# A change to a kernel

A Trainium2 kernel in Tile for eight cores. Each change is traced through the code before it is run; then its result is given, and at the end why.

## The inputs

From the reference program:

~~~python
kernel_name = 'mk_prb_d1_jaxref_r8_8cc22e'
~~~

The reference program's inputs, by name, type and shape, before any split over the cores:

~~~text
L0_attn_x: bfloat16 [32, 256, 128]
L0_attn_Wq: bfloat16 [128, 128]
L0_attn_Wk: bfloat16 [128, 128]
L0_attn_Wv: bfloat16 [128, 256]
L0_attn_Wg: bfloat16 [128, 256]
L0_attn_Wgk: bfloat16 [128, 4]
L0_attn_bgk: bfloat16 [4]
L0_attn_Wo: bfloat16 [256, 128]
L0_attn_gnorm_w: bfloat16 [64]
L0_ffn_gate_w: bfloat16 [128, 8]
L0_ffn_w1: bfloat16 [8, 128, 512]
L0_ffn_b1: bfloat16 [8, 512]
L0_ffn_w2: bfloat16 [8, 512, 128]
L0_ffn_b2: bfloat16 [8, 128]
~~~

## The kernel

This version passes the check below.

~~~python
import ml_dtypes
import numpy as np
from concourse import mybir, bass
from concourse.libnrt import (TRN2_NUM_CORES_PER_NODE, PhysicalAddress,
                              get_dma_mask_from_physical, logical_to_physical_core_id)
from concourse.kernels.custom_comms.operand import DstId, remote_transfer
BF = mybir.dt.bfloat16
F16 = mybir.dt.float16
F32 = mybir.dt.float32
I32 = mybir.dt.int32
U16 = mybir.dt.uint16
ACTF = mybir.ActivationFunctionType
ALU = mybir.AluOpType
AX = mybir.AxisListType
ENG = mybir.EngineType
NB = 4
NJ = 8
CAP = 192
NSLOT = 8 * CAP
BIG = 1e30
GROUPS = [(0, 4), (4, 8)]
ORDER = """
wu.0 wu.3 wu.2 wu.4 bn.2 wu.5 bn.1 ag.2 bn.4 xr.0 bn.6 bn.3 wu.1 ag.1 bn.0 xt.0:A bn.5 xr.1 ag.0 bn.7 ag.4
wu.6 ag.3 ag.7 ag.5 ln.0 ag.6 s16 xt.1:V cg ln.1 le.0 gh le.1 wu.7 nmr.0 gh2 xn.0:A xn.2:P wu.8 nmr.1 xn.3:V
lg xn.5:V xn.7:A xn.4:P xn.1:V tn.1 xn.6:V cc tn.0 ch xe.1:A tn.3 c5:V ch1 tn.2 xe.0:A vp.1 xe.3:V xe.2:A gk.0
ch2 qp.0 ve.1:A z.0 w0:P vp.0 ch3 z2.0 gk.1 ch5 kp.0 ge.0 ch4 qe.0 z.1 qp.1 ve.0:V vp.3 gf.0 ke.0:A rk z2.1
gg.0 ve.3:V kp.1 gm.1.1:P ge.1 qe.1 dec.0.1 ke.1:V gm.1.0:P gf.1 deb.0.2 D.0.1 gg.1 wo:V gm.2.1:P w1 dec.2.1
sl D.0.2 w2 sl1 dec.3.1 gm.2.0:P w3 D.2.1 sl2 mk:V fv dec.1.0 sl3 gm.3.0:P D.3.1 dec.2.2 c0 ra sc.0.1 ra2
D.1.0 mk1:P c1 ra1 dec.3.0 rc:P bq deb.0.0 D.2.2 gm.3.1:P dm.1.0:V D.3.0 iv c4 c2 dm.2.2:P D.0.0 dec.3.2 i0
sc.1.1 dm.3.0:P D.3.2 dec.1.2 P.0.2 ir wu.9 D.1.2 P.0.3 dec.2.0 dm.3.2:P dec.1.1 D.2.0 i1 dm.1.2:P sc.1.0
D.1.1 fm wu.10 dm.2.0:V ga.1 gp.1 fi gp.0 P.1.1 if vp.2 P.1.2 hp.4.0 ve.2:A ga.0 hp.6.0 P.1.0 gl.4.0 sc.2.0
P.1.3 hu.7.1 P.2.0 o.1 P.2.1 hu.0.1 ov.1:V gb.0.1.0 sc.3.1 gb.0.1.1 P.3.3 gb.7.1.1 sq.1:P sc.0.0 gl.6.0 P.3.2
hp.2.0 gb.7.1.0 P.0.0 hp.0.0 gl.2.0 P.0.1 ms.1 hu.3.1 gl.0.0 sc.3.0 rq.1 gb.3.1.1 hu.2.1 rr.1 P.3.1 o.0
gb.3.1.0 gb.2.1.0 P.3.0 hu.1.1 gb.2.1.1 hu.3.0 hu.1.0 ov.0:V gb.1.1.1 o.3 gb.1.0.1 rb.1 gb.1.0.0 sq.0:P ov.3:V
gb.1.1.0 hu.5.1 yd.0 gb.3.0.0 on.1 gb.5.1.1 hu.5.0 gb.5.1.0 ms.0 sq.3:V yd.1 gb.3.0.1 rq.0 gb.5.0.1 ms.3 rr.0
hu.4.1 ye.0:V gb.5.0.0 hu.6.1 gb.4.1.0 hu.7.0 rq.3 yd.2 gb.6.1.0 gb.6.1.1 sc.2.1 gb.7.0.1 yd.3 rr.3 gb.7.0.0
P.2.2 gb.4.1.1 rb.0 ye.1:V si.0 yd.6 P.2.3 yd.4 on.0 yg.0.1 o.2 yd.5 ov.2:V si.1 yd.7 yg.0.0 ye.2:A og.0:V
rb.3 og.1:V ye.3:A wx.0 sq.2:V gp.2 yg.1.0 w.0 on.3 si.2 ms.2 wx.1 gp.3 rq.2 we.0:A w.1 si.3 wx.2 rr.2 yt.0
we.1:A yt.1 em.0.1 wx.3 em.0.0 em.1.0 em.1.1 yg.1.1 og.3:V rb.2 w.3 on.2 we.3:A yt.3 og.2:V yt.2 em.3.0 w.2
em.3.1 we.2:A em.2.0 em.2.1
"""
def input_shard_spec():
    return {"L0_attn_x": (("core_a", "core_b", "hbm"), None, None)}
def _routes(node):
    table = {}
    for lg in range(TRN2_NUM_CORES_PER_NODE):
        ps = logical_to_physical_core_id(lg, node, trn_type="TRN2")
        p0 = logical_to_physical_core_id(lg - lg % 8, node, trn_type="TRN2")
        table[ps] = (lg % 8, p0, get_dma_mask_from_physical(ps, p0))
    return table
def _bf_consts():
    i = np.arange(128)
    u, t = i[:, None], i[None, :]
    parts = {
        "ident": np.eye(128),
        "cm": np.eye(128) - 1.0 / 128.0,
        "lt": (u < t) * 1.0,
        "gt": (u > t) * 1.0,
        "le": (u <= t) * 1.0,
        "nle": (u <= t) * -1.0,
        "bigi": -BIG * np.eye(128),
        "blk": ((u // 64) == (t // 64)) / 64.0,
        "sel16": ((u % 16) == (t % 16)) * 1.0,
        "ec": (i[:, None] == 0) * CAP * np.tile(np.arange(8), 8)[None, :],
    }
    off, cols = {}, []
    n = 0
    for k, v in parts.items():
        off[k] = (n, v.shape[1])
        n += v.shape[1]
        cols.append(v)
    return np.concatenate(cols, 1).astype(ml_dtypes.bfloat16), off
def _f_consts():
    p = np.arange(128)[:, None]
    jj = np.arange(8)[None, :]
    e = np.arange(8)
    parts = {
        "tok": 256.0 * (jj // 2) + 2 * p + (jj % 2),
        "tie": np.tile(8.0 - e, 8)[None, :].repeat(128, 0),
        "q16": np.arange(16)[None, :].repeat(128, 0),
        "c96": 16.0 * np.arange(96)[None, :].repeat(128, 0),
        "g8": (p // 16 == np.arange(8)[None, :]) * 1.0,
    }
    off, cols = {}, []
    n = 0
    for k, v in parts.items():
        off[k] = (n, v.shape[1])
        n += v.shape[1]
        cols.append(v.astype(np.float32))
    return np.ascontiguousarray(np.concatenate(cols, 1).astype(np.float32)), off
def kernel(tc, ins, outs):
    nc = tc.nc
    out = outs[0]
    x = ins["L0_attn_x"]
    bf_np, bf_off = _bf_consts()
    f_np, f_off = _f_consts()
    bf_tab = nc.inline_tensor(bf_np, name="bf_tab")
    NA = 384
    f_tab = nc.inline_tensor(f_np, name="f_tab")
    V, S, P, T = nc.vector, nc.scalar, nc.gpsimd, nc.tensor
    mm = nc.tensor.matmul
    with tc.sbuf_pool(name="sb", bufs=1) as sb, \
            tc.psum_pool(name="ps", bufs=2) as pp, \
            tc.manual_schedule(engines={ENG.PE, ENG.Activation, ENG.DVE, ENG.Pool}):
        def ps(shape, dt, name):
            return pp.tile(shape, dt, name=name, tag="ps", bufs=8)
        def sbt(shape, dt, name):
            return sb.tile(shape, dt, name=name)
        def bc(ap, n):
            return ap.unsqueeze(2).to_broadcast([128, ap.shape[1], n])
        xt = sbt([128, NB, 2, 128], BF, "xt")
        cb = sbt([128, bf_np.shape[1]], BF, "cb")
        cf = sbt([128, f_np.shape[1]], F32, "cf")
        def C(k):
            o, n = bf_off[k]
            return cb[:, o:o + n]
        def CF(k):
            o, n = f_off[k]
            return cf[:, o:o + n]
        def ldx(eng, b):
            eng.dma_start(out=xt[:, b], in_=x[b].rearrange("(p j) d -> p j d", j=2))
        gw = sbt([128, 8], BF, "gw")
        wq = sbt([128, 128], BF, "wq")
        wk_ = sbt([128, 128], BF, "wk_")
        wv = sbt([128, 256], BF, "wv")
        wg = sbt([128, 256], BF, "wg")
        wgk = sbt([128, 4], BF, "wgk")
        wo = sbt([128, 2, 128], BF, "wo")
        bgk = sbt([128, 4], F32, "bgk")
        gn = sbt([128, 1], F32, "gn")
        b1p = sbt([128, 512], BF, "b1p")
        b2p = sbt([128, 128], BF, "b2p")
        b1c = sbt([128, 8, 4], BF, "b1c")
        b1f = sbt([128, 8, 4], F32, "b1f")
        w1 = sbt([128, 8, 512], BF, "w1")
        w2 = sbt([128, 8, 4, 128], BF, "w2")
        ones = sbt([128, 128], BF, "ones")
        epsc = sbt([128, 1], F32, "epsc")
        aq = sbt([128, NJ, 128], F16, "aq")
        sel16 = sbt([128, 128], F16, "sel16")
        P.memset(epsc[:], 1e-5)
        wz = sbt([128, 512], BF, "wz")
        V.memset(wz[:], 0.0)
        V.memset(b1p[:], 0.0)
        V.memset(b2p[:], 0.0)
        P.memset(ones[:], 1.0)
        V.memset(aq[:], 0.0)
        xv = x.rearrange("b (p j) d -> p b (j d)", j=2)
        xtv = xt[:].rearrange("p b j d -> p b (j d)")
        nc.sync.dma_start(out=xtv[:, 0:2], in_=xv[:, 0:2])
        S.dma_start(out=xtv[:, 2:4], in_=xv[:, 2:4])
        nc.sync.dma_start(out=cb[:, 0:NA], in_=bf_tab[:, 0:NA])
        S.dma_start(out=wgk[:], in_=ins["L0_attn_Wgk"][:, :])
        S.preload_act_table_set("natural_log_exp_and_others")
        P.dma_start(out=bgk[:], in_=ins["L0_attn_bgk"][:].partition_broadcast(128))
        nc.sync.dma_start(out=wq[:], in_=ins["L0_attn_Wq"][:, :])
        nc.sync.dma_start(out=wk_[:], in_=ins["L0_attn_Wk"][:, :])
        nc.sync.dma_start(out=cb[:, NA:], in_=bf_tab[:, NA:])
        nc.sync.dma_start(out=wv[:], in_=ins["L0_attn_Wv"][:, :])
        P.dma_start(out=gw[:], in_=ins["L0_ffn_gate_w"][:, :])
        for hh in range(2):
            P.dma_start(out=gn[64 * hh:64 * hh + 64, :],
                              in_=ins["L0_attn_gnorm_w"].rearrange("(p o) -> p o", o=1))
        nc.sync.dma_start(out=cf[:], in_=f_tab[:, :])
        nc.sync.dma_start(out=wg[:], in_=ins["L0_attn_Wg"][:, :])
        nc.sync.dma_start(out=b1c[:], in_=ins["L0_ffn_b1"].rearrange("e (f c) -> f e c", c=4))
        nc.sync.dma_start(out=wo[:], in_=ins["L0_attn_Wo"].rearrange("(c p) d -> p c d", p=128))
        nc.sync.dma_start(out=b1p[0:8, :], in_=ins["L0_ffn_b1"][:, :])
        nc.sync.dma_start(out=b2p[0:8, :], in_=ins["L0_ffn_b2"][:, :])
        for q in range(2):
            s = slice(4 * q, 4 * q + 4)
            nc.sync.dma_start(out=w1[:, s], in_=ins["L0_ffn_w1"][s].rearrange("e d f -> d e f"))
            nc.sync.dma_start(out=w2[:, s], in_=ins["L0_ffn_w2"][s].rearrange("e (p c) d -> p e c d", c=4))
        recv = sbt([128, 8, NB, 256], BF, "recv")
        xn = sbt([128, NJ, 128], BF, "xn")
        xnT = sbt([128, NB, 256], BF, "xnT")
        xnf = xnT[:].rearrange("p a b -> p (a b)")
        xT = sbt([128, NJ, 128], BF, "xT")
        st = sbt([128, NJ, 6], F32, "st")
        mv = sbt([128, NJ, 2], F32, "mv")
        rstd = sbt([128, NJ], F32, "rstd")
        lnv = sbt([128, NJ], F32, "lnv")
        nmr = sbt([128, NJ], F32, "nmr")
        ghi = sbt([128, 8], BF, "ghi")
        glo = sbt([128, 8], BF, "glo")
        gb = sbt([128, NB, 2, 4], BF, "gb")
        gm = sbt([128, NB, 2, 4, 128], BF, "gm")
        qT = sbt([128, 1024], BF, "qT")
        kT = sbt([128, 1024], BF, "kT")
        v = sbt([128, 8, 256], BF, "v")
        dd = sbt([128, NB, 3, 4, 128], BF, "dd")
        pm = sbt([128, NB, 4, 384], BF, "pm")
        osv = sbt([128, NB, 2, 256], BF, "osv")
        sq = sbt([128, NB, 2, 256], BF, "sq")
        rs = sbt([128, NB, 2, 2, 2], BF, "rs")
        rl = sbt([128, NB, 8], F32, "rl")
        nhalf = sbt([128, 8], F32, "nhalf")
        mk0 = sbt([128, NJ, 8], F32, "mk0")
        wsb = sbt([128, NB, 2, 128], F32, "wsb")
        mk = sbt([128, NJ, 8], BF, "mk")
        mb = sbt([128, 512], F32, "mb")
        fvb = sbt([128, 1], BF, "fvb")
        flag = sbt([128, 1], I32, "flag")
        hF = sbt([128, 4, 512], BF, "hF")
        P.memset(nhalf[:], -0.5)
        lm = sbt([128, NJ, 8], F32, "lm")
        sc = sbt([128, NJ, 8], F32, "sc")
        mx = sbt([128, NJ], F32, "mx")
        m2 = sbt([128, NJ], F32, "m2")
        oh = sbt([128, NJ, 8], BF, "oh")
        ohf = oh[:].rearrange("p a b -> p (a b)")
        lim = sbt([128, NJ], F32, "lim")
        rke = sbt([128, NJ, 8], F32, "rke")
        pos = sbt([128, NJ], F32, "pos")
        ovf = sbt([128, NJ], F32, "ovf")
        posi = sbt([128, NJ], I32, "posi")
        pq = sbt([128, NJ], I32, "pq")
        pc = sbt([128, NJ], F16, "pc")
        c16 = sbt([128, 96, NJ], F16, "c16")
        bq = sbt([128, 96, NJ], F16, "bq")
        inv0 = sbt([128, 96], F16, "inv0")
        inv = sbt([128, 96], U16, "inv")
        xsT = sbt([128, NSLOT], BF, "xsT")
        ssum = sbt([128, NJ], F32, "ssum")
        ew = sbt([128, NJ], F32, "ew")
        b2T = sbt([128, 8], F32, "b2T")
        wos = sbt([128, 2, 128], BF, "wos")
        pg = sbt([128, NJ, 8], F16, "pg")
        hT = sbt([128, 8, 4, CAP], BF, "hT")
        sg = sbt([128, NB, 2, 256], BF, "sg")
        groups = GROUPS
        ytg = [sbt([128, (hi - lo) * CAP + 2], BF, f"yT{lo}") for lo, hi in groups]
        cmg = sbt([128, 2, 66], U16, "cmg")
        off16 = sbt([128, 2 * 64], F16, "off16")
        yg = [[sbt([128, 520], BF, f"yg{g}{hf}") for hf in range(2)] for g in range(len(groups))]
        P.memset(cmg[:], 0)
        P.memset(off16[:], 0.0)
        for g, (lo, hi) in enumerate(groups):
            P.memset(off16[0:16, 64 * g:64 * g + 64], float(1 - lo * CAP))
            P.memset(ytg[g][:, 0:1], 0.0)
            P.memset(ytg[g][:, (hi - lo) * CAP + 1:(hi - lo) * CAP + 2], 0.0)
        bank = {}
        VP = {"P": P, "V": V, "": V}
        def evac(eng, out, in_):
            (S.copy if eng == "A" else V.tensor_copy)(out=out, in_=in_)
        def f_wu(eng, i):
            if i == 0:
                bank["wu"] = ps([128, 512], F32, "wu")
            mm(bank["wu"][:], lhsT=wz[:, 0:128], rhs=wz[:], start=True, stop=True)
        def f_bn(eng, jj):
            V.bn_stats(out=st[:, jj, :], in_=xt[:, jj // 2, jj % 2, :])
        def f_ag(eng, jj):
            V.bn_aggr(out=mv[:, jj, :], in_=st[:, jj, :])
        def f_ln(eng, q):
            js = slice(4 * q, 4 * q + 4)
            S.activation(out=lnv[:, js], in_=mv[:, js, 1], func=ACTF.Ln, bias=epsc[:])
        def f_le(eng, q):
            js = slice(4 * q, 4 * q + 4)
            S.activation(out=rstd[:, js], in_=lnv[:, js], func=ACTF.Exp, scale=-0.5)
        def f_nmr(eng, q):
            js = slice(4 * q, 4 * q + 4)
            V.scalar_tensor_tensor(out=nmr[:, js], in0=mv[:, js, 0], scalar=-1.0, in1=rstd[:, js],
                                   op0=ALU.mult, op1=ALU.mult)
        def f_xn(eng, jj):
            xin = xt[:, jj // 2, jj % 2, :]
            if eng == "A":
                S.activation(out=xn[:, jj, :], in_=xin, func=ACTF.Identity,
                             scale=rstd[:, jj:jj + 1], bias=nmr[:, jj:jj + 1])
            else:
                {"P": P, "V": V}[eng].tensor_scalar(out=xn[:, jj, :], in0=xin, scalar1=rstd[:, jj:jj + 1],
                                                    scalar2=nmr[:, jj:jj + 1], op0=ALU.mult, op1=ALU.add)
        def f_tn(eng, b):
            bank["xnp", b] = t = ps([128, 2, 128], BF, "xnp")
            for j in range(2):
                T.transpose(out=t[:, j, :], in_=xn[:, 2 * b + j, :], identity=C("ident"))
        def f_xe(eng, b):
            evac(eng, xnT[:, b, :].rearrange("d (p j) -> d j p", j=2), bank["xnp", b][:])
        zt = [sbt([128, 4, 4], F32, f"z{q}") for q in range(2)]
        zb = [sbt([128, 16], F32, f"za{q}") for q in range(2)]
        def f_gk(eng, q):
            bank["gk", q] = t = ps([128, 4, 4], F32, "gk")
            for i in range(4):
                tt = 4 * q + i
                mm(t[:, i, :], lhsT=xnf[:, 128 * tt:128 * tt + 128], rhs=wgk[:], start=True, stop=True)
        def f_z(eng, q):
            V.tensor_tensor(out=zt[q][:], in0=bank["gk", q][:], in1=bgk[:].unsqueeze(1).to_broadcast([128, 4, 4]),
                            op=ALU.add)
        def f_z2(eng, q):
            zf = zt[q][:].rearrange("p a b -> p (a b)")
            V.scalar_tensor_tensor(out=zb[q][:], in0=zf, scalar=-1.0, in1=zf, op0=ALU.mult, op1=ALU.min)
        def f_ge(eng, q):
            S.activation(out=zb[q][:], in_=zb[q][:], func=ACTF.Exp)
        def f_gf(eng, q):
            S.activation(out=zb[q][:], in_=zb[q][:], func=ACTF.Ln, bias=1.0)
        def f_gg(eng, q):
            V.scalar_tensor_tensor(out=gb[:, 2 * q:2 * q + 2].rearrange("p b t h -> p (b t h)"),
                                   in0=zt[q][:].rearrange("p a h -> p (a h)"), scalar=0.0, in1=zb[q][:],
                                   op0=ALU.min, op1=ALU.subtract)
        def f_gm(eng, b, t):
            if eng == "P":
                P.affine_select(out=gm[:, b, t], in_=bc(gb[:, b, t], 128), pattern=[[0, 4], [1, 128]],
                                compare_op=ALU.is_ge, fill=0.0, base=0, channel_multiplier=-1)
            else:
                V.tensor_tensor(out=gm[:, b, t], in0=C("le").unsqueeze(1).to_broadcast([128, 4, 128]),
                                in1=bc(gb[:, b, t], 128), op=ALU.mult)
        def cum(t, b, tile, start):
            for h in range(4):
                mm(t[:, h, :], lhsT=gb[:, b, tile, h:h + 1].to_broadcast([128, 128]), rhs=C("le"),
                   start=start and h == 0, stop=h == 3, skip_group_check=True)
        def gts(t):
            mm(t[:], lhsT=C("bigi"), rhs=C("gt").unsqueeze(1).to_broadcast([128, 4, 128]), start=True, stop=False,
               skip_group_check=True)
        def f_dec(eng, b, i):
            bank["d", b, i] = t = ps([128, 4, 128], F32, "d")
            if i == 1:
                mm(t[:], lhsT=C("gt"), rhs=bc(gb[:, b, 0], 128), start=True, stop=False, skip_group_check=True)
                cum(t, b, 1, False)
            else:
                mm(t[:], lhsT=C("gt"), rhs=gm[:, b, i // 2], start=True, stop=True)
        def f_dek(eng, b, i):
            bank["d", b, i] = t = ps([128, 4, 128], F32, "d")
            gts(t)
            mm(t[:], lhsT=C("gt"), rhs=gm[:, b, i // 2], start=False, stop=True, skip_group_check=True)
        def f_deb(eng, b, i):
            bank["d", b, i] = t = ps([128, 4, 128], F32, "d")
            gts(t)
            mm(t[:], lhsT=C("nle"), rhs=bc(gb[:, b, i // 2], 128), start=False, stop=False, skip_group_check=True)
            cum(t, b, i // 2, False)
        def f_D(eng, b, i):
            S.activation(out=dd[:, b, i], in_=bank["d", b, i][:], func=ACTF.Exp, scale=1.0 / 16.0)
        def f_dm(eng, b, i):
            if eng == "P":
                P.affine_select(out=dd[:, b, i], in_=dd[:, b, i], pattern=[[0, 4], [1, 128]],
                                compare_op=ALU.is_ge, fill=0.0, base=0, channel_multiplier=-1)
            else:
                V.tensor_tensor(out=dd[:, b, i], in0=dd[:, b, i],
                                in1=C("le").unsqueeze(1).to_broadcast([128, 4, 128]), op=ALU.mult)
        def f_qp(eng, q):
            bank["q", q] = t = ps([128, 512], F32, "q")
            mm(t[:], lhsT=wq[:], rhs=xnf[:, 512 * q:512 * q + 512], start=True, stop=True)
        def f_qe(eng, q):
            S.activation(out=qT[:, 512 * q:512 * q + 512], in_=bank["q", q][:], func=ACTF.Copy,
                         scale=float(32 ** -0.5))
        def f_kp(eng, q):
            bank["k", q] = t = ps([128, 512], F32, "k")
            mm(t[:], lhsT=wk_[:], rhs=xnf[:, 512 * q:512 * q + 512], start=True, stop=True)
        def f_ke(eng, q):
            evac(eng, kT[:, 512 * q:512 * q + 512], bank["k", q][:])
        def f_vp(eng, b):
            bank["v", b] = t = ps([128, 2, 256], F32, "v")
            for i in range(2):
                tt = 2 * b + i
                mm(t[:, i, :], lhsT=xnf[:, 128 * tt:128 * tt + 128], rhs=wv[:], start=True, stop=True)
        def f_ve(eng, b):
            evac(eng, v[:, 2 * b:2 * b + 2, :], bank["v", b][:])
        def f_sc(eng, b, pr):
            t0, t1 = 256 * b, 256 * b + 128
            ts = [ps([128, 384], F32, "a") for _ in range(2)]
            for c0, kk, n in ((0, t0, 256), (256, t1, 128)):
                for i in range(2):
                    hp = slice(64 * pr + 32 * i, 64 * pr + 32 * i + 32)
                    mm(ts[i][:, c0:c0 + n], lhsT=kT[hp, kk:kk + 128], rhs=qT[hp, kk:kk + n], start=True, stop=True)
            for i in range(2):
                bank["a", b, 2 * pr + i] = ts[i]
        def f_P(eng, b, h):
            V.tensor_tensor(out=pm[:, b, h].rearrange("s (i t) -> s i t", i=3),
                            in0=bank["a", b, h][:].rearrange("s (i t) -> s i t", i=3), in1=dd[:, b, :, h, :],
                            op=ALU.mult)
        def f_o(eng, b):
            bank["o", b] = t = ps([128, 2, 256], F32, "o")
            for pr in range(2):
                for h in (2 * pr, 2 * pr + 1):
                    m = 64 * (h % 2)
                    mm(t[m:m + 64, pr, :], lhsT=v[:, 2 * b, 64 * h:64 * h + 64], rhs=pm[:, b, h, 0:256],
                       start=True, stop=False, skip_group_check=True)
                for h in (2 * pr, 2 * pr + 1):
                    m = 64 * (h % 2)
                    mm(t[m:m + 64, pr, 128:256], lhsT=v[:, 2 * b + 1, 64 * h:64 * h + 64],
                       rhs=pm[:, b, h, 256:384], start=False, stop=True, skip_group_check=True)
        def f_ov(eng, b):
            evac(eng, osv[:, b], bank["o", b][:])
        def f_sq(eng, b):
            if eng == "A":
                S.activation(out=sq[:, b], in_=osv[:, b], func=ACTF.Square)
            else:
                VP[eng].tensor_tensor(out=sq[:, b], in0=osv[:, b], in1=osv[:, b], op=ALU.mult)
        def f_ms(eng, b):
            bank["m", b] = t = ps([128, 2, 2, 2], F32, "m")
            for i in range(2):
                for c in range(2):
                    mm(t[:, i, c, :], lhsT=sq[:, b, c, 128 * i:128 * i + 128], rhs=C("blk")[:, 0:128:64],
                       start=True, stop=True)
        def f_rq(eng, b):
            V.tensor_scalar(out=rl[:, b], in0=bank["m", b][:].rearrange("p a b c -> p (a b c)"), scalar1=1e-5,
                            scalar2=None, op0=ALU.add)
        def f_rr(eng, b):
            P.tensor_tensor(out=rs[:, b].rearrange("p a b c -> p (a b c)"), in0=rl[:, b], in1=nhalf[:], op=ALU.pow)
        def f_rl(eng, b):
            S.activation(out=rl[:, b], in_=bank["m", b][:].rearrange("p a b c -> p (a b c)"), func=ACTF.Ln,
                         bias=epsc[:])
        def f_ra_(eng, b):
            S.activation(out=rs[:, b].rearrange("p a b c -> p (a b c)"), in_=rl[:, b], func=ACTF.Exp, scale=-0.5)
        def f_rb(eng, b):
            bank["r", b] = t = ps([128, 2, 256], F32, "r")
            for j in range(2):
                for c in range(2):
                    for i in range(2):
                        mm(t[64 * i:64 * i + 64, c, 128 * j:128 * j + 128],
                           lhsT=rs[:, b, j, c, i:i + 1].to_broadcast([128, 64]), rhs=C("ident"), start=True, stop=True)
        def f_on(eng, b):
            V.tensor_tensor(out=osv[:, b], in0=osv[:, b], in1=bank["r", b][:], op=ALU.mult)
        def f_xr(eng, q):
            bank["xr", q] = t = ps([128, 4, 128], BF, "xr")
            for i in range(4):
                jj = 4 * q + i
                T.transpose(out=t[:, i, :], in_=xt[:, jj // 2, jj % 2, :], identity=C("ident"))
        def f_xt(eng, q):
            evac(eng, xT[:, 4 * q:4 * q + 4, :], bank["xr", q][:])
        def f_cg(eng):
            bank["cg"] = t = ps([128, 8], F32, "cg")
            mm(t[:], lhsT=C("cm"), rhs=gw[:], start=True, stop=True)
        def f_gh(eng):
            V.tensor_copy(out=ghi[:], in_=bank["cg"][:])
        def f_gh2(eng):
            V.tensor_tensor(out=glo[:], in0=bank["cg"][:], in1=ghi[:], op=ALU.subtract)
        def f_lg(eng):
            bank["lg"] = t = ps([128, NJ, 8], F32, "lg")
            for jj in range(NJ):
                mm(t[:, jj, :], lhsT=xT[:, jj, :], rhs=ghi[:], start=True, stop=False)
                mm(t[:, jj, :], lhsT=xT[:, jj, :], rhs=glo[:], start=False, stop=True)
        def f_ch(eng):
            V.tensor_reduce(out=mx[:], in_=bank["lg"][:], axis=AX.X, op=ALU.max)
        def f_ch1(eng):
            V.tensor_tensor(out=lm[:], in0=bank["lg"][:], in1=bc(mx[:], 8), op=ALU.subtract)
        def f_ch2(eng):
            V.scalar_tensor_tensor(out=sc[:].rearrange("p a b -> p (a b)"), in0=lm[:].rearrange("p a b -> p (a b)"),
                                   scalar=0.0, in1=CF("tie"), op0=ALU.is_equal, op1=ALU.mult)
        def f_ch3(eng):
            V.tensor_reduce(out=m2[:], in_=sc[:], axis=AX.X, op=ALU.max)
        def f_ch4(eng):
            V.tensor_tensor(out=oh[:], in0=sc[:], in1=bc(m2[:], 8), op=ALU.is_equal)
        def f_ch5(eng):
            V.tensor_scalar(out=lim[:], in0=m2[:], scalar1=float(-CAP), scalar2=float(9 * CAP), op0=ALU.mult,
                            op1=ALU.add)
        def f_rk(eng):
            bank["rk"] = t = ps([128, NJ * 8], F32, "rk")
            mm(t[:], lhsT=C("lt"), rhs=ohf, start=True, stop=False, skip_group_check=True)
            for k in range(1, NJ):
                mm(t[:, 8 * k:], lhsT=ones[:], rhs=ohf[:, 0:64 - 8 * k], start=False, stop=False,
                   skip_group_check=True)
            mm(t[:], lhsT=ones[:], rhs=C("ec"), start=False, stop=True, skip_group_check=True)
        def f_sl(eng):
            V.tensor_tensor(out=rke[:], in0=bank["rk"][:].rearrange("p (a b) -> p a b", b=8), in1=oh[:], op=ALU.mult)
        def f_sl1(eng):
            V.tensor_reduce(out=pos[:], in_=rke[:], axis=AX.X, op=ALU.add)
        def f_sl2(eng):
            V.tensor_tensor(out=ovf[:], in0=pos[:], in1=lim[:], op=ALU.is_ge)
        def f_sl3(eng):
            V.scalar_tensor_tensor(out=posi[:], in0=ovf[:], scalar=4096.0, in1=pos[:], op0=ALU.mult, op1=ALU.add)
        aqs = aq[:, :, 0:16]
        def f_ra(eng):
            V.tensor_scalar(out=pq[:], in0=posi[:], scalar1=15, scalar2=None, op0=ALU.bitwise_and)
        def f_ra1(eng):
            V.tensor_tensor(out=pc[:], in0=posi[:], in1=pq[:], op=ALU.subtract)
        def f_ra2(eng):
            VP[eng].tensor_tensor(out=aqs, in0=CF("q16").unsqueeze(1).to_broadcast([128, NJ, 16]), in1=bc(pq[:], 16),
                                  op=ALU.is_equal)
        def f_cc(eng):
            P.tensor_copy(out=c16[:], in_=CF("c96").unsqueeze(2).to_broadcast([128, 96, NJ]))
        def f_s16(eng):
            P.tensor_copy(out=sel16[:], in_=C("sel16"))
        def f_bq(eng):
            V.tensor_tensor(out=bq[:], in0=c16[:], in1=pc[:].unsqueeze(1).to_broadcast([128, 96, NJ]),
                            op=ALU.is_equal)
        def f_rc(eng):
            VP[eng].tensor_tensor(out=aqs, in0=aqs, in1=bc(CF("tok"), 16), op=ALU.mult)
        def f_iv(eng):
            bank["iv"] = t = ps([128, 96], F32, "iv")
            for jj in range(NJ):
                mm(t[:], lhsT=aq[:, jj, :], rhs=bq[:, :, jj], start=(jj == 0), stop=(jj == NJ - 1))
        def f_i0(eng):
            V.tensor_copy(out=inv0[:], in_=bank["iv"][:])
        def f_ir(eng):
            bank["ir"] = t = ps([128, 96], F32, "ir")
            mm(t[:], lhsT=sel16[:], rhs=inv0[:], start=True, stop=True)
        def f_i1(eng):
            V.tensor_copy(out=inv[:], in_=bank["ir"][:])
        def f_ga(eng, q):
            P.indirect_copy(xsT[:, 768 * q:768 * q + 768], xnf, inv[:, 48 * q:48 * q + 48], True)
        def f_w0(eng):
            VP[eng].tensor_tensor(out=lm[:], in0=lm[:], in1=bc(rstd[:], 8), op=ALU.mult)
        def f_w1(eng):
            S.activation(out=lm[:], in_=lm[:], func=ACTF.Exp)
        def f_w2(eng):
            V.tensor_reduce(out=ssum[:], in_=lm[:], axis=AX.X, op=ALU.add)
        def f_w3(eng):
            V.reciprocal(out=ew[:], in_=ssum[:])
        def f_wo(eng):
            VP[eng].tensor_scalar(out=wos[:], in0=wo[:], scalar1=gn[:], scalar2=None, op0=ALU.mult)
        def f_mk(eng):
            VP[eng].tensor_tensor(out=mk0[:], in0=oh[:], in1=bc(ew[:], 8), op=ALU.mult)
        def f_mk1(eng):
            VP[eng].tensor_tensor(out=mk[:], in0=mk0[:], in1=bc(ovf[:], 8), op=ALU.mult)
        def f_fv(eng):
            V.tensor_reduce(out=fvb[:], in_=ovf[:], axis=AX.X, op=ALU.max)
        def f_fm(eng):
            bank["F0"] = t = ps([128, 512], F32, "F0")
            mm(t[:, 0:1], lhsT=ones[:], rhs=fvb[:], start=True, stop=True)
        def f_fi(eng):
            V.tensor_scalar(out=flag[:], in0=bank["F0"][:, 0:1], scalar1=1.0, scalar2=None, op0=ALU.min)
        def f_if(eng):
            n = nc.values_load(flag[0:1, 0:1], min_val=0, max_val=1,
                               skip_runtime_bounds_check_because="the flag is min(count, 1)")
            h_ps, y_ps = bank["F0"], ps([128, 512], F32, "F1")
            with tc.If(n > 0, preferred_fallthrough_block=False):
                with tc.For_i(0, 8) as e:
                    for hf in range(2):
                        for k in range(4):
                            mm(y_ps[:, 128 * k:128 * k + 128],
                               lhsT=mk[:, 4 * hf + k, bass.ds(e, 1)].to_broadcast([128, 128]), rhs=C("ident"),
                               start=True, stop=True)
                        V.tensor_copy(out=mb[:], in_=y_ps[:])
                        for c in range(4):
                            mm(h_ps[:], lhsT=w1[:, bass.ds(e, 1), :].rearrange("d o (f c) -> d (o c) f", c=4)[:, c, :],
                               rhs=xnf[:, 512 * hf:512 * hf + 512], start=True, stop=True)
                            S.activation(out=hF[:, c, :], in_=h_ps[:], func=ACTF.Gelu,
                                         bias=b1f[:, bass.ds(e, 1), c:c + 1].rearrange("p o c -> p (o c)"))
                        for c in range(4):
                            mm(y_ps[:], lhsT=w2[:, bass.ds(e, 1), c, :].rearrange("p o d -> p (o d)"), rhs=hF[:, c, :],
                               start=(c == 0), stop=(c == 3))
                        mbv = mb[:].rearrange("d (k t) -> d k t", k=4)
                        for bb in range(2):
                            V.scalar_tensor_tensor(
                                out=mbv[:, 2 * bb:2 * bb + 2, :],
                                in0=y_ps[:].rearrange("d (b p j) -> d b j p", b=2, j=2)[:, bb], scalar=b2T[:, bass.ds(e, 1)],
                                in1=mbv[:, 2 * bb:2 * bb + 2, :], op0=ALU.add, op1=ALU.mult)
                        V.tensor_tensor(out=xT[:, 4 * hf:4 * hf + 4, :], in0=xT[:, 4 * hf:4 * hf + 4, :], in1=mbv,
                                        op=ALU.add)
            S.preload_act_table_set("gelu_and_others")
        def f_c0(eng):
            VP[eng].tensor_tensor(out=pg[:], in0=CF("g8").unsqueeze(1).to_broadcast([128, NJ, 8]),
                                  in1=bc(posi[:], 8), op=ALU.mult)
        def f_c1(eng):
            bank["cm"] = t = ps([128, 192], F32, "cm")
            tg = t[:, 0:128].rearrange("p (g s) -> p g s", g=2)
            for g in range(2):
                mm(tg[:, g, :], lhsT=sel16[:], rhs=pg[:].rearrange("p a b -> p (a b)"), start=(g == 0), stop=False,
                   skip_group_check=True)
            mm(t[:, 0:128], lhsT=sel16[:], rhs=off16[:], start=False, stop=True, skip_group_check=True)
            mm(t[:, 128:136], lhsT=b2p[:], rhs=C("ident")[:, 0:8], start=True, stop=True, skip_group_check=True)
        def f_c2(eng):
            V.tensor_scalar(out=cmg[:, :, 0:64], in0=bank["cm"][:, 0:128].rearrange("p (g s) -> p g s", g=2),
                            scalar1=0.0, scalar2=float(4 * CAP + 1), op0=ALU.max, op1=ALU.min)
        def f_c4(eng):
            V.tensor_copy(out=b2T[:], in_=bank["cm"][:, 128:136])
        def f_c5(eng):
            VP[eng].tensor_copy(out=b1f[:], in_=b1c[:])
        def f_hp(eng, e, q, bias=True):
            bank["h", e, q] = t = ps([128, 2, 256], F32, "h")
            for i in range(2):
                c = 2 * q + i
                if bias:
                    mm(t[:, i, 0:CAP], lhsT=b1p[:].rearrange("r (f c) -> r c f", c=4)[:, c, :],
                       rhs=C("ident")[:, e:e + 1].to_broadcast([128, CAP]), start=True, stop=False)
                mm(t[:, i, 0:CAP], lhsT=w1[:, e, :].rearrange("d (f c) -> d c f", c=4)[:, c, :],
                   rhs=xsT[:, CAP * e:CAP * e + CAP], start=not bias, stop=True)
        def f_hu(eng, e, q):
            f_hp(eng, e, q, False)
        def f_gl(eng, e, q):
            S.activation(out=hT[:, e, 2 * q:2 * q + 2, :], in_=bank["h", e, q][:, :, 0:CAP], func=ACTF.Gelu)
        def f_gb(eng, e, q, i):
            c = 2 * q + i
            S.activation(out=hT[:, e, c, :], in_=bank["h", e, q][:, i, 0:CAP], func=ACTF.Gelu, bias=b1f[:, e, c:c + 1])
        def f_yd(eng, e):
            if e % 2 == 0:
                bank["y", e // 2] = ps([128, 2, CAP], F32, "y")
            y = bank["y", e // 2][:, e % 2, :]
            mm(y, lhsT=b2p[:], rhs=C("ident")[:, e:e + 1].to_broadcast([128, CAP]), start=True, stop=False)
            for c in range(4):
                mm(y, lhsT=w2[:, e, c, :], rhs=hT[:, e, c, :], start=False, stop=(c == 3))
        def f_ye(eng, p):
            g, r = p // 2, 1 + 2 * CAP * (p % 2)
            evac(eng, ytg[g][:, r:r + 2 * CAP], bank["y", p][:].rearrange("p a b -> p (a b)"))
        def f_yg(eng, g, hf):
            P.indirect_copy(yg[g][hf][:, 0:516], ytg[g][:], cmg[:, g, 32 * hf:32 * hf + 33], True)
        def f_gp(eng, b):
            bank["g", b] = t = ps([128, 2, 256], F32, "g")
            for c in range(2):
                mm(t[:, c, :], lhsT=wg[:, 128 * c:128 * c + 128], rhs=xnT[:, b, :], start=True, stop=True)
        def f_si(eng, b):
            S.activation(out=sg[:, b], in_=bank["g", b][:], func=ACTF.Silu)
        def f_og(eng, b):
            VP[eng].tensor_tensor(out=osv[:, b], in0=osv[:, b], in1=sg[:, b], op=ALU.mult)
        def f_wx(eng, b):
            bank["w", b] = t = ps([128, 2, 128], F32, "w")
            for j in range(2):
                mm(t[:, j, :], lhsT=xT[:, 2 * b + j, :], rhs=C("ident"), start=(j == 0), stop=False,
                   skip_group_check=True)
        def f_w(eng, b):
            for j in range(2):
                for c in range(2):
                    mm(bank["w", b][:, j, :], lhsT=osv[:, b, c, :].rearrange("f (p j) -> f j p", j=2)[:, j, :],
                       rhs=wos[:, c, :], start=False, stop=(c == 1), skip_group_check=True)
        def f_yt(eng, b):
            bank["yt", b] = t = ps([128, 2, 128], F32, "yt")
            n = len(groups)
            for j in range(2):
                o = 256 * (b % 2) + 128 * j
                for g in range(n):
                    mm(t[:, j, :], lhsT=yg[g][b // 2][:, o:o + 128], rhs=C("ident"), start=(g == 0), stop=(g == n - 1))
        def f_we(eng, b):
            evac(eng, wsb[:, b], bank["w", b][:])
        def f_em(eng, b, j):
            jj = 2 * b + j
            V.scalar_tensor_tensor(out=recv[:, 0, b, 128 * j:128 * j + 128], in0=bank["yt", b][:, j, :],
                                   scalar=ew[:, jj:jj + 1], in1=wsb[:, b, j, :], op0=ALU.mult, op1=ALU.add)
        ops = {k[2:]: fn for k, fn in locals().items() if k.startswith("f_") and callable(fn)}
        for item in ORDER.split():
            name, _, eng = item.partition(":")
            parts = name.split(".")
            ops[parts[0]](eng, *[int(i) for i in parts[1:]])
        same = _routes(0) == _routes(1)
        ov = out.rearrange("(r b) (p j) d -> b p r (j d)", b=NB, j=2)
        seq = sorted(range(NB), key=lambda b: max(ORDER.find(f"em.{b}.{j}") for j in range(2)))
        with tc.collective(replica_groups=[list(range(8))], shared_outs=[recv[:, 1:8]], sems=NB) as cc:
            for arm in tc.SwitchCoreId([ENG.Pool, ENG.SP], n=TRN2_NUM_CORES_PER_NODE if same else 512):
                rt = _routes(arm.node_id_4 & 1)
                rank, p0, mask = rt[arm.pa.phys]
                if rank == 0:
                    cc.wait_entry_barrier(synchronizes=[recv[:, 1:8, bb] for bb in range(NB)])
                    tot = sum(bin(m).count("1") for (r, p, m) in rt.values() if p == arm.pa.phys and r != 0)
                    for b in seq:
                        nc.sync.dma_start(out=ov[b, :, 0], in_=recv[:, 0, b])
                        cc.wait_inc(cc.sems[b], tot, acquire=[recv[:, 1:8, b]])
                        nc.sync.dma_start(out=ov[b, :, 1:8], in_=recv[:, 1:8, b])
                else:
                    pa = PhysicalAddress.from_phys(p0)
                    for b in seq:
                        cc.remote_dma_fused([remote_transfer(
                            dst_ids=[DstId(rid=pa.rid, pnc=pa.pnc)], dma_engine_mask=mask,
                            remote_sem=cc.sems[b].sem, src=recv[:, 0, b], dst=recv[:, rank, b])])
~~~

## The check

Each version is built for the chip and then run in the instruction-level simulator with its race detector on. The run must end, and the outputs must be finite and agree with the reference within bounds. A version can fail by a data race, a semaphore race, a deadlock, NaN or inf, wrong values, a read of memory that it has not written, or a refusal by the build. The simulator fills memory that was never written with NaN and refuses most reads of bytes that still belong to an earlier tile. Tile gives a tile its slot at its first write; tiles of one tag take their slots in the order in which the code first writes them, while other ready work may be reordered; a deadlock over slots is found when the kernel is built.

## Change 1, to the kernel above

~~~diff
--- before.py
+++ after.py
@@ -20,24 +20,23 @@
 BIG = 1e30
 GROUPS = [(0, 4), (4, 8)]
 ORDER = """
-wu.0 wu.3 wu.2 wu.4 bn.2 wu.5 bn.1 ag.2 bn.4 xr.0 bn.6 bn.3 wu.1 ag.1 bn.0 xt.0:A bn.5 xr.1 ag.0 bn.7 ag.4
-wu.6 ag.3 ag.7 ag.5 ln.0 ag.6 s16 xt.1:V cg ln.1 le.0 gh le.1 wu.7 nmr.0 gh2 xn.0:A xn.2:P wu.8 nmr.1 xn.3:V
-lg xn.5:V xn.7:A xn.4:P xn.1:V tn.1 xn.6:V cc tn.0 ch xe.1:A tn.3 c5:V ch1 tn.2 xe.0:A vp.1 xe.3:V xe.2:A gk.0
-ch2 qp.0 ve.1:A z.0 w0:P vp.0 ch3 z2.0 gk.1 ch5 kp.0 ge.0 ch4 qe.0 z.1 qp.1 ve.0:V vp.3 gf.0 ke.0:A rk z2.1
-gg.0 ve.3:V kp.1 gm.1.1:P ge.1 qe.1 dec.0.1 ke.1:V gm.1.0:P gf.1 deb.0.2 D.0.1 gg.1 wo:V gm.2.1:P w1 dec.2.1
-sl D.0.2 w2 sl1 dec.3.1 gm.2.0:P w3 D.2.1 sl2 mk:V fv dec.1.0 sl3 gm.3.0:P D.3.1 dec.2.2 c0 ra sc.0.1 ra2
-D.1.0 mk1:P c1 ra1 dec.3.0 rc:P bq deb.0.0 D.2.2 gm.3.1:P dm.1.0:V D.3.0 iv c4 c2 dm.2.2:P D.0.0 dec.3.2 i0
-sc.1.1 dm.3.0:P D.3.2 dec.1.2 P.0.2 ir wu.9 D.1.2 P.0.3 dec.2.0 dm.3.2:P dec.1.1 D.2.0 i1 dm.1.2:P sc.1.0
-D.1.1 fm wu.10 dm.2.0:V ga.1 gp.1 fi gp.0 P.1.1 if vp.2 P.1.2 hp.4.0 ve.2:A ga.0 hp.6.0 P.1.0 gl.4.0 sc.2.0
-P.1.3 hu.7.1 P.2.0 o.1 P.2.1 hu.0.1 ov.1:V gb.0.1.0 sc.3.1 gb.0.1.1 P.3.3 gb.7.1.1 sq.1:P sc.0.0 gl.6.0 P.3.2
-hp.2.0 gb.7.1.0 P.0.0 hp.0.0 gl.2.0 P.0.1 ms.1 hu.3.1 gl.0.0 sc.3.0 rq.1 gb.3.1.1 hu.2.1 rr.1 P.3.1 o.0
-gb.3.1.0 gb.2.1.0 P.3.0 hu.1.1 gb.2.1.1 hu.3.0 hu.1.0 ov.0:V gb.1.1.1 o.3 gb.1.0.1 rb.1 gb.1.0.0 sq.0:P ov.3:V
-gb.1.1.0 hu.5.1 yd.0 gb.3.0.0 on.1 gb.5.1.1 hu.5.0 gb.5.1.0 ms.0 sq.3:V yd.1 gb.3.0.1 rq.0 gb.5.0.1 ms.3 rr.0
-hu.4.1 ye.0:V gb.5.0.0 hu.6.1 gb.4.1.0 hu.7.0 rq.3 yd.2 gb.6.1.0 gb.6.1.1 sc.2.1 gb.7.0.1 yd.3 rr.3 gb.7.0.0
-P.2.2 gb.4.1.1 rb.0 ye.1:V si.0 yd.6 P.2.3 yd.4 on.0 yg.0.1 o.2 yd.5 ov.2:V si.1 yd.7 yg.0.0 ye.2:A og.0:V
-rb.3 og.1:V ye.3:A wx.0 sq.2:V gp.2 yg.1.0 w.0 on.3 si.2 ms.2 wx.1 gp.3 rq.2 we.0:A w.1 si.3 wx.2 rr.2 yt.0
-we.1:A yt.1 em.0.1 wx.3 em.0.0 em.1.0 em.1.1 yg.1.1 og.3:V rb.2 w.3 on.2 we.3:A yt.3 og.2:V yt.2 em.3.0 w.2
-em.3.1 we.2:A em.2.0 em.2.1
+wu.0 wu.1 wu.3 wu.4 bn.2 wu.2 bn.3 bn.7 wu.5 bn.5 bn.6 xr.0 ag.5 ag.2 bn.4 cg bn.1 wu.6 xt.0:A ag.4 bn.0 xr.1
+ag.1 gh ag.0 ag.3 s16 ag.7 ag.6 ln.0 gh2 ln.1 xt.1:V le.0 wu.7 le.1 nmr.0 lg nmr.1 xn.3:P xn.1:A xn.0:V xn.2:V
+wu.8 xn.5:A cc xn.6:V tn.0 tn.1 xn.4:V wu.10 xe.0:A ch tn.2 xn.7:V xe.1:A vp.0 c5:P ch1 xe.2:A tn.3 qp.0 ch2
+ve.0:A xe.3:V gk.0 vp.2 w0:P kp.0 z.0 ch3 w1 gk.1 z2.0 ve.2:A kn.1 ch4 gp.2 ke.0:V rk ge.0 qe.0 vp.1 sl qp.1
+gf.0 z.1 ve.1:A sl1 sc.0 z2.1 gg.0 w2 gm.1.0:P eq.0 ge.1 ch5 qe.1 w3 deb.0.0 sl2 mk:V sl3 gm.1.1:P gf.1 mk1:V
+ee.0 ra fv deb.0.1 ra2 D.0.0 gg.1 qs.0:V gm.3.1:P gm.2.0:V eq.1 dec.1.1 D.0.1 gm.3.0:P gm.2.1:V wu.9 ee.1
+dec.3.1 rc:P ra1 D.1.1 P.0.1 dec.3.0 qs.1:P dec.2.1 D.3.1 kn.0 bq dm.1.1:P vp.3 D.3.0 kp.1 wo:V P.0.0 dm.3.1:P
+ve.3:A iv D.2.1 ks.0 dm.3.0:P fm dec.2.0 fi ke.1:A i0 S.0 dm.2.1:P c0 ks.1 ir dec.1.0 D.2.0 c1 i1 S.1 ga.1
+se.0:A c2 sc.3 D.1.0 dm.2.0:V o.0 c4 se.1:A P.3.0 if ov.0:A hp.6.0 dm.1.0:P hp.4.0 sq.0:V gl.6.0 P.3.1 ga.0
+sc.2 ms.0 hp.7.0 P.2.0 o.3 rq.0 P.2.1 hu.6.1 gl.7.0 rr.0 hp.0.0 gb.6.1.0 ov.3:V hp.1.0 gb.6.1.1 hp.2.0 gl.4.0
+sq.3:V hp.3.0 gl.1.0 gl.2.0 ms.3 yd.6 rq.3 gl.3.0 rr.3 hu.0.1 gl.0.0 o.2 gb.0.1.0 hu.1.1 gb.0.1.1 sc.1 ov.2:V
+gb.1.1.1 yd.0 gb.1.1.0 P.1.1 sq.2:A hu.3.1 yd.1 P.1.0 gb.3.1.0 ms.2 gb.3.1.1 hu.2.1 ye.0:V hp.5.0 gb.2.1.0
+rq.2 o.1 rr.2 gl.5.0 hu.7.1 gb.2.1.1 wx.0 ov.1:V hu.4.1 gb.7.1.1 yd.2 gb.7.1.0 sq.1:V gb.4.1.1 hu.5.1 yd.7
+gb.5.1.1 ms.1 gb.5.1.0 rb.2 ye.3:A rq.1 yd.3 rr.1 on.2 gb.4.1.0 wx.2 si.2 wx.1 yd.4 ye.1:V rb.0 yd.5 yg.0.1
+on.0 rb.1 ye.2:A gp.3 og.2:V rb.3 on.1 si.3 yg.1.1 gp.1 gp.0 on.3 si.1 w.2 wx.3 si.0 we.2:V yg.1.0 yt.2 og.3:V
+yt.3 em.2.1 w.3 em.2.0 og.0:V yg.0.0 we.3:A og.1:V w.0 em.3.0 w.1 we.0:A em.3.1 we.1:V yt.1 yt.0 em.1.0 em.0.1
+em.0.0 em.1.1
 """
 def input_shard_spec():
     return {"L0_attn_x": (("core_a", "core_b", "hbm"), None, None)}
@@ -188,8 +187,12 @@
         qT = sbt([128, 1024], BF, "qT")
         kT = sbt([128, 1024], BF, "kT")
         v = sbt([128, 8, 256], BF, "v")
-        dd = sbt([128, NB, 3, 4, 128], BF, "dd")
-        pm = sbt([128, NB, 4, 384], BF, "pm")
+        dd = sbt([128, NB, 2, 4, 128], BF, "dd")
+        eqs = sbt([128, 2, 264], BF, "eqs")
+        ks = sbt([128, NB, 128], BF, "ks")
+        qs = sbt([128, NB, 128], BF, "qs")
+        ss = sbt([128, NB, 64], BF, "ss")
+        pm = sbt([128, NB, 4, 256], BF, "pm")
         osv = sbt([128, NB, 2, 256], BF, "osv")
         sq = sbt([128, NB, 2, 256], BF, "sq")
         rs = sbt([128, NB, 2, 2, 2], BF, "rs")
@@ -312,20 +315,16 @@
                skip_group_check=True)
         def f_dec(eng, b, i):
             bank["d", b, i] = t = ps([128, 4, 128], F32, "d")
-            if i == 1:
-                mm(t[:], lhsT=C("gt"), rhs=bc(gb[:, b, 0], 128), start=True, stop=False, skip_group_check=True)
-                cum(t, b, 1, False)
-            else:
-                mm(t[:], lhsT=C("gt"), rhs=gm[:, b, i // 2], start=True, stop=True)
+            mm(t[:], lhsT=C("gt"), rhs=gm[:, b, i], start=True, stop=True)
         def f_dek(eng, b, i):
             bank["d", b, i] = t = ps([128, 4, 128], F32, "d")
             gts(t)
-            mm(t[:], lhsT=C("gt"), rhs=gm[:, b, i // 2], start=False, stop=True, skip_group_check=True)
+            mm(t[:], lhsT=C("gt"), rhs=gm[:, b, i], start=False, stop=True, skip_group_check=True)
         def f_deb(eng, b, i):
             bank["d", b, i] = t = ps([128, 4, 128], F32, "d")
             gts(t)
-            mm(t[:], lhsT=C("nle"), rhs=bc(gb[:, b, i // 2], 128), start=False, stop=False, skip_group_check=True)
-            cum(t, b, i // 2, False)
+            mm(t[:], lhsT=C("nle"), rhs=bc(gb[:, b, i], 128), start=False, stop=False, skip_group_check=True)
+            cum(t, b, i, False)
         def f_D(eng, b, i):
             S.activation(out=dd[:, b, i], in_=bank["d", b, i][:], func=ACTF.Exp, scale=1.0 / 16.0)
         def f_dm(eng, b, i):
@@ -353,30 +352,60 @@
                 mm(t[:, i, :], lhsT=xnf[:, 128 * tt:128 * tt + 128], rhs=wv[:], start=True, stop=True)
         def f_ve(eng, b):
             evac(eng, v[:, 2 * b:2 * b + 2, :], bank["v", b][:])
-        def f_sc(eng, b, pr):
-            t0, t1 = 256 * b, 256 * b + 128
-            ts = [ps([128, 384], F32, "a") for _ in range(2)]
-            for c0, kk, n in ((0, t0, 256), (256, t1, 128)):
-                for i in range(2):
-                    hp = slice(64 * pr + 32 * i, 64 * pr + 32 * i + 32)
-                    mm(ts[i][:, c0:c0 + n], lhsT=kT[hp, kk:kk + 128], rhs=qT[hp, kk:kk + n], start=True, stop=True)
+        def f_kn(eng, q):
+            bank["kn", q] = t = ps([128, 2, 128], F32, "kn")
             for i in range(2):
-                bank["a", b, 2 * pr + i] = ts[i]
-        def f_P(eng, b, h):
-            V.tensor_tensor(out=pm[:, b, h].rearrange("s (i t) -> s i t", i=3),
-                            in0=bank["a", b, h][:].rearrange("s (i t) -> s i t", i=3), in1=dd[:, b, :, h, :],
-                            op=ALU.mult)
+                tt = 4 * q + 2 * i
+                mm(t[:, i, :], lhsT=xnf[:, 128 * tt:128 * tt + 128], rhs=wk_[:], start=True, stop=True)
+        def f_eq(eng, q):
+            bank["eq", q] = t = ps([128, 264], F32, "eq")
+            for i in range(2):
+                mm(t[:, 128 * i:128 * i + 128], lhsT=bc(gb[:, 2 * q + i, 1], 32), rhs=C("le"), start=True, stop=True)
+            mm(t[:, 256:264], lhsT=C("gt"), rhs=gb[:, 2 * q:2 * q + 2, 0, :], start=True, stop=True)
+        def f_ee(eng, q):
+            S.activation(out=eqs[:, q], in_=bank["eq", q][:], func=ACTF.Exp, scale=1.0 / 16.0)
+        def f_ks(eng, q):
+            V.tensor_tensor(out=ks[:, 2 * q:2 * q + 2].rearrange("p b (h d) -> p (b h) d", h=4),
+                            in0=bank["kn", q][:].rearrange("p b (h d) -> p (b h) d", h=4),
+                            in1=bc(eqs[:, q, 256:264], 32), op=ALU.mult)
+        def f_qs(eng, q):
+            VP[eng].tensor_tensor(out=qs[:, 2 * q:2 * q + 2],
+                                  in0=qT[:, 512 * q:512 * q + 512].rearrange("p (b i t) -> p b i t", b=2, i=2)[:, :, 1, :],
+                                  in1=eqs[:, q, 0:256].rearrange("p (b t) -> p b t", b=2), op=ALU.mult)
+        def f_S(eng, q):
+            bank["S", q] = t = ps([128, 2, 64], F32, "S")
+            for i in range(2):
+                b = 2 * q + i
+                for h in range(4):
+                    mm(t[32 * h:32 * h + 32, i, :], lhsT=ks[:, b, 32 * h:32 * h + 32],
+                       rhs=v[:, 2 * b, 64 * h:64 * h + 64], start=True, stop=True)
+        def f_se(eng, q):
+            evac(eng, ss[:, 2 * q:2 * q + 2], bank["S", q][:])
+        def f_sc(eng, b):
+            ts = [ps([128, 2, 2, 128], F32, "a") for _ in range(2)]
+            for pr in range(2):
+                for t in range(2):
+                    k0 = 256 * b + 128 * t
+                    for i in range(2):
+                        hp = slice(64 * pr + 32 * i, 64 * pr + 32 * i + 32)
+                        mm(ts[i][:, t, pr, :], lhsT=kT[hp, k0:k0 + 128], rhs=qT[hp, k0:k0 + 128], start=True, stop=True)
+            for i in range(2):
+                bank["a", b, i] = ts[i]
+        def f_P(eng, b, i):
+            V.tensor_tensor(out=pm[:, b, i::2, :].rearrange("s h (t n) -> s t h n", t=2),
+                            in0=bank["a", b, i][:], in1=dd[:, b, :, i::2, :], op=ALU.mult)
         def f_o(eng, b):
             bank["o", b] = t = ps([128, 2, 256], F32, "o")
             for pr in range(2):
+                for i in range(2):
+                    for h in (2 * pr, 2 * pr + 1):
+                        m = 64 * (h % 2)
+                        mm(t[m:m + 64, pr, 128 * i:128 * i + 128], lhsT=v[:, 2 * b + i, 64 * h:64 * h + 64],
+                           rhs=pm[:, b, h, 128 * i:128 * i + 128], start=True, stop=(i == 0), skip_group_check=True)
                 for h in (2 * pr, 2 * pr + 1):
                     m = 64 * (h % 2)
-                    mm(t[m:m + 64, pr, :], lhsT=v[:, 2 * b, 64 * h:64 * h + 64], rhs=pm[:, b, h, 0:256],
-                       start=True, stop=False, skip_group_check=True)
-                for h in (2 * pr, 2 * pr + 1):
-                    m = 64 * (h % 2)
-                    mm(t[m:m + 64, pr, 128:256], lhsT=v[:, 2 * b + 1, 64 * h:64 * h + 64],
-                       rhs=pm[:, b, h, 256:384], start=False, stop=True, skip_group_check=True)
+                    mm(t[m:m + 64, pr, 128:256], lhsT=ss[32 * h:32 * h + 32, b, :],
+                       rhs=qs[32 * h:32 * h + 32, b, :], start=False, stop=True, skip_group_check=True)
         def f_ov(eng, b):
             evac(eng, osv[:, b], bank["o", b][:])
         def f_sq(eng, b):
~~~

### Trace

1. Hunks, in order.
 - `ORDER`: rewritten. It adds `kn eq ee ks qs S se`; `sc` and `P` take new arguments.
 - Tiles: `dd` becomes [128,4,2,4,128] and `pm` [128,4,4,256]; `eqs`, `ks`, `qs`, `ss` are new.
 - `f_dec/f_dek/f_deb`: index `i` instead of `i // 2`; the cross-tile case is gone.
 - `f_kn`, `f_eq`, `f_S`: three new PSUM tiles of tag "ps". `f_ee`, `f_ks`, `f_qs`, `f_se` read them or `qT`.
 - `f_sc`: two banks per batch, holding [t, pr, 128]. `f_P`: one multiply per head parity.
 - `f_o`: intra-tile products plus a K=32 product of `ss` and `qs`.

2. Is the new mathematics equal to the old? `f_eq` columns 0:256 give, on partition 32h+d, the sum of `gb[u,b,1,h]` over u<=n. Columns 256:264 give the sum over u>s of tile 0. After `Exp` with 1/16, their product is the decay from s in tile 0 to n in tile 1. The removed `i == 1` block formed that same sum. `qT` carries 32**-0.5 once, and `qs` inherits it. All exponents are sums of log-sigmoids, so factors are at most 1. Equal, apart from bf16 rounding.

3. Are the indices right? `kn`: q=0 gives tt=0,2; q=1 gives tt=4,6, which is tile 0 of each batch. `S` uses `v[:, 2 * b]`, also tile 0. `qs` selects `[:, :, 1, :]`, tile 1. `bc(eqs[:, q, 256:264], 32)` is [128,8,32] in (b h) order, matching `p (b h) d`. `P` with i=1 writes heads 1,3 as [s,t,h,n], from `ts[1]` [128,2,2,128] (pr=0 is head 1, pr=1 is head 3) and `dd[:, b, :, 1::2, :]`. Three free dimensions each.

4. Does every unmasked block get masked? `dec` gives exponent 0 below the diagonal, so exp is 1 there. The list has dec 1.1, 3.1, 3.0, 2.1, 2.0, 1.0 and `dm` for the same six, each before the corresponding `P`. Batch 0 uses `deb`, whose `gts` puts -1e30 at s>n. The needed `gm` 1.0, 1.1, 2.0, 2.1, 3.0, 3.1 all appear first. No stale `dd` index remains.

5. Are the new tiles written before they are read? `gg.0` precedes `eq.0`, then `ee.0`, then `qs.0`; `gg.1 eq.1 ee.1 qs.1:P` likewise. `kn.0` and `ee.0` precede `ks.0`; `ve.0` and `ve.1` precede `S.0`; `ve.3` precedes `S.1`. `se.0` precedes `o.0`, and `se.1` precedes `o.3`. `qs.1:P` reads SBUF only, so GpSimd is legal. `ks` reads PSUM through one input only.

6. Older chains in the new order: `ch4` precedes `rk`; `ch5` precedes `sl2`; `sl3 ra ra2 rc:P ra1 bq iv i0 ir i1 ga.1` holds. `c0 c1 c2 c4` stand before `if`, as do `mk1` and `fi`. Each `yd.e` follows its `gl.e.0`, `gb.e.1.0` and `gb.e.1.1`; for the last ones, `gb.4.1.0` is before `yd.4` and `gb.5.1.0` before `yd.5`. `ye.1` precedes `yg.0.1`, and `ye.2`, `ye.3` precede `yg.1.1`. `og.2` precedes `w.2`. The final em.1.1 follows `we.1` and `yt.1`.

7. Can eight slots deadlock? Live tiles counted in list order: after `gp.2`, 6 (wu, gk1, k0, kn1, g2, q0 with lg, v0 and v2 gone). After `sc.0`: wu, kn1, g2, q1, a, a = 6. `eq.0` 7; `qe.1` 6; `deb.0.0` 7; `ee.0` 6; `deb.0.1` 7; `D.0.0` 6; `eq.1` 7; `dec.1.1` 8. Then `D.0.1` 7, `wu.9` 6, `ee.1` 5. Around `sc.3` and `o.0` it is 7; at `if`, F1 makes 5. The tail reaches 7 at `rb.2`. The count never exceeds 8, so no allocation waits for a reader later in the list.

8. Does a `start` destroy an unfinished sum? In `f_o`, i=0 starts on columns 0:128 of its quadrants, and i=1 starts on 128:256, clearing bits of finished columns only. The K=32 product then finds the bits of 128:256 set and adds. pr=1 starts only after pr=0 is complete. `f_S` starts each head in its own quadrant, and its quadrants 0 to 3 at i=0 are finished before i=1. `f_eq` has three single-matmul groups. All close.

9. Is any bank written from two row tiles at once? `f_sc` puts pr=0 (rows 32i) and pr=1 (rows 64+32i) into the same `ts[i]`. The sequence at the seam is rows 0 to bank A, rows 32 to bank B, rows 64 to bank A, all 128 output partitions. The Trainium skill's page on PSUM says two TensorE writes from different row tiles into one bank and quadrant can collide, and its TensorE page says row tiles overlap with starts about 4 ns apart. Nothing between these matmuls waits. The removed `f_sc` had one row tile per bank.
 In `f_o`, heads 0 and 1 also come from rows 0 and 32, but into quadrants 0-1 and 2-3, and the measured collision is per quadrant; heads 2 and 3, from rows 64 and 96, write those quadrants of the same bank again at pr=1.

10. How does that meet the check? On silicon the seam in step 9 is a real hazard. Taken one after another in program order, these matmuls store the right values: the columns are disjoint (`ts[i][:, t, pr, :]`). Whether the simulator's race detector models overlapping row tiles on one engine is not shown by the code. A detector of accesses that nothing orders has both accesses on one in-order engine. The suspicion stays open, not certain.

11. Are the operands legal? `lhsT=bc(gb[...],32)` is [128,4,32], 128 weights; `rhs=gb[:, 2 * q:2 * q + 2, 0, :]` is [128,2,4] against an [128,8] output, equal in count but not in shape form. The Trainium skill does not say how the builder compares these. `f_S` outputs start at 0, 32, 64, 96 with M=32, and `ss`/`qs` start at the same partition 32h: both legal positions. Each output fits 2 KiB: 264, 256, 128 and 512 fp32.

12. Activation tables and space: `sq.2:A` uses Square among Gelus; the Silu calls all come after the last `gb`. SBUF shrinks by 8192 bytes in `dd` and `pm` and grows by 1056+1024+1024+512.

13. Weighing: data flow, masks, slots and accumulation bits all close. What remains is the row tiles in `f_sc` and `f_o` (a possible bank conflict) and the 2-D/3-D matmul forms in `f_eq`. The riskiest new access is `ts[i][:, t, pr, :]` for pr=1, closed for values in program order by its disjoint columns, but not closed against a collision. The forecast leans to a pass, with a bank conflict as the main alternative.

Verdict before the run: it passes the check (chance of passing: 60 in 100).

### Result

The version was refused by the build.

~~~text
AssertionError: matmul: the stationary operand (lhsT) lowers to [[32, 128], [1, 4], [0, 32]], which must be a [K, M] pattern with exactly one free dimension (got 3 dims including the partition dim); slice or rearrange lhsT so its free dims merge (the compiler back end: "RHS AP can only have one free dimension")
~~~

## Why change 1 failed

Another version passed the same check. Against the failing version (the hunks that bear on the fault; 2 others are left out):

~~~diff
--- before.py
+++ after.py
@@ -360,7 +360,9 @@
         def f_eq(eng, q):
             bank["eq", q] = t = ps([128, 264], F32, "eq")
             for i in range(2):
-                mm(t[:, 128 * i:128 * i + 128], lhsT=bc(gb[:, 2 * q + i, 1], 32), rhs=C("le"), start=True, stop=True)
+                for h in range(4):
+                    mm(t[32 * h:32 * h + 32, 128 * i:128 * i + 128],
+                       lhsT=gb[:, 2 * q + i, 1, h:h + 1].to_broadcast([128, 32]), rhs=C("le"), start=True, stop=True)
             mm(t[:, 256:264], lhsT=C("gt"), rhs=gb[:, 2 * q:2 * q + 2, 0, :], start=True, stop=True)
         def f_ee(eng, q):
             S.activation(out=eqs[:, q], in_=bank["eq", q][:], func=ACTF.Exp, scale=1.0 / 16.0)
~~~

The build stops in `f_eq`, at `mm(t[:, 128 * i:128 * i + 128], lhsT=bc(gb[:, 2 * q + i, 1], 32), rhs=C("le"), start=True, stop=True)`. `bc` is `ap.unsqueeze(2).to_broadcast([128, ap.shape[1], n])`. `gb` is [128, NB, 2, 4], so a row holds 4·2·4 = 32 elements and `gb[:, 2 * q + i, 1]` is four heads at step 1. After `bc(..., 32)` the pattern is [[32, 128], [1, 4], [0, 32]], exactly the one printed. Steps 1 and 0 cannot merge into one free dimension. The message states the rule: the stationary operand must be a [K, M] pattern with exactly one free dimension.

The repair is the `f_eq` hunk. It issues one matmul per head with `lhsT=gb[:, 2 * q + i, 1, h:h + 1].to_broadcast([128, 32])`, a single free dimension of step 0 and count 32. Each writes `t[32 * h:32 * h + 32, 128 * i:128 * i + 128]`, the same 128 output partitions in four pieces. This cures the operand and keeps the arithmetic. The two hunks left out are not needed to explain this message, which concerns only this operand.

The build refuses the version, so no program exists and nothing reaches a chip.

The trace in hindsight. Step 11 went wrong. It expanded the operand correctly, "`lhsT=bc(gb[...],32)` is [128,4,32], 128 weights", then judged only the product 4·32 = 128 and turned its doubt to the moving operand `gb[:, 2 * q:2 * q + 2, 0, :]`. That operand is unchanged in the passing version. Steps 1 and 0 in the stationary pattern were never tested for merging. The passing kernel gave a strong hint: `bc(gb[:, b, 0], 128)` appears there only as `rhs`, while every broadcast `lhsT`, as in `cum`, `f_rb` and `f_if`, is one `h:h + 1`, `i:i + 1` or `bass.ds(e, 1)` column with one free dimension. Step 13 then named the "2-D/3-D matmul forms in `f_eq`" without following them.

The seam of step 9, two row tiles in one bank within `f_sc`, is real as described. The build stopped before any simulation of this version, and the hunk printed above does not touch `f_sc`, so nothing shown here tells whether the detector would have reported it.

To carry over. When a change puts a broadcast view into `lhsT`, write out its lowered [step, count] pairs and check that the free ones merge into one, rather than only counting the weights. In this kernel the same `bc` view stands legally as `rhs`.
